# A change to a kernel

A Trainium2 kernel in raw Bass. Each change is traced through the code before it is run; then its result is given, and at the end why.

## The inputs

From the reference program:

~~~python
kernel_name = 'mk_dlrm_tower_d1_rec_r8_5e5980'
~~~

The reference program's inputs, by name, type and shape:

~~~text
r_dense_features: float32 [2048, 128]
ids: int32 [2048, 26]
tbl_0: float32 [1000, 128]
tbl_1: float32 [1250, 128]
tbl_2: float32 [12500, 128]
tbl_3: float32 [125000, 128]
tbl_4: float32 [1000, 128]
tbl_5: float32 [1000, 128]
tbl_6: float32 [12500, 128]
tbl_7: float32 [1250, 128]
tbl_8: float32 [1000, 128]
tbl_9: float32 [12500, 128]
tbl_10: float32 [12500, 128]
tbl_11: float32 [12500, 128]
tbl_12: float32 [1250, 128]
tbl_13: float32 [1000, 128]
tbl_14: float32 [12500, 128]
tbl_15: float32 [1250, 128]
tbl_16: float32 [12500, 128]
tbl_17: float32 [1000, 128]
tbl_18: float32 [12500, 128]
tbl_19: float32 [1250, 128]
tbl_20: float32 [1250, 128]
tbl_21: float32 [1250, 128]
tbl_22: float32 [1250, 128]
tbl_23: float32 [1000, 128]
tbl_24: float32 [1250, 128]
tbl_25: float32 [1000, 128]
W_top1: float32 [607, 512]
b_top1: float32 [512]
W_top2: float32 [512, 256]
b_top2: float32 [256]
W_top3: float32 [256, 1]
~~~

## The kernel

This version passes the check below. Lines that stand in the diff are not repeated here, as marked.

~~~python
from contextlib import ExitStack
import concourse.bass as bass
from concourse import mybir
P = 128
ALU = mybir.AluOpType
ACT = mybir.ActivationFunctionType
F32 = mybir.dt.float32
I32 = mybir.dt.int32
# ... lines 9 to 15 stand in the diff
    N = F + 1
    H1, H2 = w1.shape[1], w2.shape[1]
    M1, M2 = H1 // P, H2 // P
    L2 = M1 * M2
# ... lines 20 to 43 stand in the diff
    KT = 8
# ... lines 45 to 53 stand in the diff
            return ctx.enter_context(nc.sbuf_tensor(name, shape, dt))
        def ps(name, shape):
            return ctx.enter_context(nc.psum_tensor(name, shape, F32))
        def sem(name):
            return ctx.enter_context(nc.semaphore(name))
# ... lines 59 to 65 stand in the diff
        x_lo = sb("x_lo", [P, JG + 1, R], F32R)
        w_hi = sb("w_hi", [P, JG + 1, H1], F32R)
        w_lo = sb("w_lo", [P, JG + 1, H1], F32R)
        w2_sb = sb("w2_sb", [P, M1, H2])
        w3_sb = sb("w3_sb", [P, M2])
        b1_sb = sb("b1_sb", [P, M1])
        b2_sb = sb("b2_sb", [P, M2])
        h1_sb = sb("h1_sb", [P, M1, R])
        h2_sb = sb("h2_sb", [P, M2, R])
        y_sb = sb("y_sb", [P, B // P])
        y_rows = sb("y_rows", [B // P, P])
        ids_all = h1_sb[:, 0:2, :].rearrange("p m r -> p (m r)")[:, 0:B // P * F].bitcast(I32).rearrange(
            "p (t f) -> p t f", f=F)
# ... lines 79 to 102 stand in the diff
        h2_ps = ps("h2_ps", [P, M2, R])
        ids_ps = ps("ids_ps", [P, 512])
        fetch_ps = ps("fetch_ps", [P, 512])
        ones_set = sem("ones_set")
        ident_made = sem("ident_made")
        picks_zero = sem("picks_zero")
        picks_made = sem("picks_made")
# ... lines 110 to 120 stand in the diff
        dense_w_in = sem("dense_w_in")
        mlp_w_in = sem("mlp_w_in")
        dense_w_sum = sem("dense_w_sum")
        x_hi_made = sem("x_hi_made")
        x_lo_made = sem("x_lo_made")
        idx_in = [sem(f"idx_in{v}") for v in range(4)]
        dense_in = [sem(f"dense_in{u}") for u in range(2)]
        gathered = [[sem(f"gathered{u}_{k}") for k in range(NG)] for u in range(2)]
        tiles_begun = sem("tiles_begun")
        transposed = sem("transposed")
        vecs_by_act = sem("vecs_by_act")
        vecs_by_dve = sem("vecs_by_dve")
        ids_spread = sem("ids_spread")
        compared = sem("compared")
        onehot_used = sem("onehot_used")
        fetched = sem("fetched")
        dots_done = sem("dots_done")
        inter_by_act = sem("inter_by_act")
        inter_by_dve = sem("inter_by_dve")
        h1_done = sem("h1_done")
        relu1_done = sem("relu1_done")
        h2_done = sem("h2_done")
        relu2_done = sem("relu2_done")
        y_done = sem("y_done")
        y_kept = sem("y_kept")
        y_turned = sem("y_turned")
        y_ready = sem("y_ready")
# ... lines 148 to 155 stand in the diff
                step((i, 1), (i, 0))
                step((i + 1, 0), (i, 1))
            last_step(PASSES - 1)
        def columns(i, r):
            if isinstance(i, int) and i == PASSES - 1 and r > 0:
                return slice((r - 1) * P, r * P)
            return slice(0, R)
        def h1_half(half, spare):
            return fetch_ps[:].rearrange("p (m r) -> p m r", r=R) if spare and half else h1_ps
        block = ctx.enter_context(nc.Block())
        @block.sync
        def _(sp):
            def load_idx(i, v):
                sp.dma_start(idx[v][:], ids[bass.ds(i * (4 * P) + v * P, P), :]).then_inc(idx_in[v], 16)
            def load_dense(i, v):
                u = v % 2
                sp.dma_start(rows[u][:, 0, :], dense[bass.ds(i * (4 * P) + v * P, P), :]).then_inc(dense_in[u], 16)
            load_idx(0, 0)
            sp.dma_start(ids_all, ids.rearrange("(t p) f -> p t f", p=P)).then_inc(ids_in, 16)
            for v in range(1, 4):
                load_idx(0, v)
            for v in range(2):
# ... lines 178 to 198 stand in the diff
                load_dense(*((i, v + 2) if v < 2 else (i + 1, v - 2)))
                if more:
                    load_idx(i + 1, v)
            with sp.Fori(0, PASSES - 1) as i:
                for v in range(4):
                    refill(i, v, True)
            for v in range(2):
                refill(PASSES - 1, v, False)
            sp.wait_ge(y_ready, 1)
            sp.dma_start(out.rearrange("(t p) o -> t (p o)", p=P), y_rows[:]).then_inc(out_written, 16)
            sp.wait_ge(out_written, 16)
        @block.gpsimd
# ... lines 211 to 223 stand in the diff
            pool.affine_select(out=ident[:], in_=ones[:], compare_op=ALU.is_equal, fill=0.0, base=0,
                               pattern=[[-1, P]], channel_multiplier=1).then_inc(ident_made, 1)
            pool.wait_ge(picks_zero, 1)
            pool.affine_select(out=pick_f, in_=pick_f, compare_op=ALU.not_equal, fill=1.0, base=0,
                               pattern=[[-1, X], [0, P]], channel_multiplier=1).then_inc(picks_made, 1)
            with pool.Fori(0, PASSES) as i:
                for v in range(4):
                    pool.wait_ge(idx_in[v], i * 16 + 16)
                    pool.wait_ge(transposed, i * (4 * NG) + groups_of(v - 1))
                    pool.sem_inc(tiles_begun, 1)
                    gather_tile(v)
        @block.tensor
        def _(pe):
            def transpose_rows(i, v, ks=range(NG), after=lambda k: None):
                u = v % 2
                for k in ks:
                    group = groups[k]
                    kk = v * NG + k
                    n_gathers = len([f for f in group if f])
                    pe.wait_ge(gathered[u][k], i * (32 * n_gathers) + (v // 2 + 1) * 16 * n_gathers)
                    if k == 0:
# ... lines 245 to 252 stand in the diff
            def dots(i, v):
                end = (v + 1) * NG
                vs = vecs[v // 2][:, v % 2]
                pe.wait_ge(vecs_by_act, i * (2 * NG) + (end + 1) // 2 + 1)
                pe.wait_ge(vecs_by_dve, i * (2 * NG) + end // 2 + 1)
                if v % 2 == 0:
                    pe.wait_ge(fetched, i * (2 * X) + (v // 2 + 1) * X)
                if not (isinstance(i, int) and i == 0 and v == 0):
                    pe.wait_ge(inter_by_act, i * (4 * NA) + v * NA)
# ... lines 262 to 292 stand in the diff
                tiles = i * 4 + (r + 1) * 2 if cols == slice(0, R) else i * 4 + r + 2
                bank = h1_half(half, spare)
                for n in some:
                    m, at = divmod(n, 3 * (JG + 1))
# ... lines 297 to 302 stand in the diff
                        pe.wait_ge(fetched, ROUNDS * X)
                    elif n == 0:
                        pe.wait_ge(relu1_done, i * (2 * M1) + r * M1 + M1 // 2)
                    if n == 2 * (JG + 1) and half == 0:
                        pe.wait_ge(x_lo_made, tiles)
                    if at < 2 * (JG + 1):
                        jj, w, x = at // 2, (w_hi, w_lo)[at % 2], x_hi
                    else:
                        jj, w, x = at - 2 * (JG + 1), w_hi, x_lo
                    last = pe.matmul(bank[:, m, cols], w[:, jj, c0:c0 + P], x[:, jj, cols],
                                     start=(at == 0), stop=(at == 3 * (JG + 1) - 1))
                    if n == L1 - 1:
                        last.then_inc(h1_done, 1)
            def layer2(i, r, some):
                cols = columns(i, r)
                for n in some:
                    m, k = n // M1, n % M1
                    if n == 0:
                        pe.wait_ge(relu1_done, i * (2 * M1) + (r + 1) * M1)
                    last = pe.matmul(h2_ps[:, m, cols], w2_sb[:, k, m * P:(m + 1) * P],
                                     h1_sb[:, k, cols], start=(k == 0), stop=(k == M1 - 1))
                    if n == L2 - 1:
                        last.then_inc(h2_done, 1)
            def layer3(i, r):
                pe.wait_ge(relu2_done, i * (2 * M2) + (r + 1) * M2)
                cols = columns(i, r)
                for t in range(cols.start // P, cols.stop // P):
                    for k in range(M2):
                        last = pe.matmul(h1_ps[:, 0, t:t + 1], h2_sb[:, k, t * P:(t + 1) * P], w3_sb[:, k:k + 1],
                                         start=(k == 0), stop=(k == M2 - 1))
                last.then_inc(y_done, 1)
            pe.sem_inc(transposed, groups_of(0))
            pe.wait_ge(ident_made, 1)
            pe.wait_ge(ids_cast, X)
            for n, bank in enumerate((vec_ps[0], vec_ps[1], ids_ps, fetch_ps)):
                for t in range(4):
                    last = pe.transpose(bank[0:X, t * P:(t + 1) * P], ids_f[:, 4 * n + t, :], ident[:])
                last.then_inc(ids_turned, 1)
            pe.wait_ge(ids_ready, 4)
            pe.wait_ge(picks_cast, 1)
            def fetch_first(items_):
# ... lines 344 to 350 stand in the diff
                i, r = now
                v = r * 2
                if prev:
                    spread_ids(i * 2 + r + 1, 0)
# ... lines 355 to 437 stand in the diff
                        copy_vecs(act, nc.scalar.copy, i, v, k, vecs_by_act)
# ... lines 439 to 448 stand in the diff
                act.wait_ge(inter_by_dve, i * (4 * ND) + (v + 1) * ND)
                nc.scalar.copy(x_hi[:, :, (v % 2) * P:(v % 2 + 1) * P], inter[:]).then_inc(x_hi_made, 1)
# ... lines 451 to 456 stand in the diff
                        k = what * (M1 // 2) + m
                        nc.scalar.activation(h1_sb[:, k, cols], bank[:, m, cols], ACT.Relu,
                                             bias=b1_sb[:, k:k + 1]).then_inc(relu1_done, 1)
                else:
                    act.wait_ge(h2_done, i * 2 + r + 1)
                    for m in range(M2):
                        nc.scalar.activation(h2_sb[:, m, cols], h2_ps[:, m, cols], ACT.Relu,
                                             bias=b2_sb[:, m:m + 1]).then_inc(relu2_done, 1)
# ... lines 465 to 497 stand in the diff
                take_products(i, 2)
                rectify(i, 0, 1)
                split_input(i, 2)
# ... lines 501 to 529 stand in the diff
            for k, f in enumerate(SPREAD):
                dve.tensor_copy(ids_f[:, :, k], ids_all[:, :, f - 1]).then_inc(ids_cast, 1)
            dve.wait_ge(rows_counted, 1)
            dve.tensor_copy(row_of[:], row_of_i[:]).then_inc(rows_cast, 1)
            dve.wait_ge(picks_made, 1)
            dve.tensor_copy(pick[:], pick_f).then_inc(picks_cast, 1)
# ... lines 536 to 543 stand in the diff
                dve.tensor_tensor(piece(n, False), staged_piece(n), piece(n, True).bitcast(F32),
                                  ALU.subtract).then_inc(lo_made, 1)
# ... lines 546 to 571 stand in the diff
                dve.tensor_tensor(x_lo[:, :, mine], inter[:], x_hi[:, :, mine].bitcast(F32),
                                  ALU.subtract).then_inc(x_lo_made, 1)
            def keep_y(i, r):
                dve.wait_ge(y_done, i * 2 + r + 1)
                cols = columns(i, r)
                a, n = cols.start // P, (cols.stop - cols.start) // P
                at = i * 4 + r * 2 if n > 1 else i * 4 + 2 + a
                dve.tensor_copy(y_sb[:, bass.ds(at, n)], h1_ps[:, 0, a:a + n]).then_inc(y_kept, 1)
            def step(now, prev):
                i, r = now
# ... lines 582 to 619 stand in the diff
            dve.wait_ge(y_turned, 1)
# ... lines 621 to 636 stand in the diff
    import concourse.bacc as bacc
    from concourse.bass_utils import run_bass_kernel_spmd
    nc = bacc.Bacc("TRN2", target_bir_lowering=False, num_devices=1)
    given = {name: np.ascontiguousarray(inputs[name]) for name in INPUTS}
    given["W_top1_laid"] = lay_out_w1(given["W_top1"])
    arrays, aps = {}, {}
    for name, a in given.items():
        arrays[f"in_{name}"] = a
        aps[name] = nc.dram_tensor(f"in_{name}", a.shape, mybir.dt.from_np(a.dtype), kind="ExternalInput").ap()
    batch = aps["r_dense_features"].shape[0]
    out = nc.dram_tensor("out", (batch, 1), F32, kind="ExternalOutput").ap()
    dlrm_tower(nc, aps["r_dense_features"], aps["ids"], [aps[t] for t in TABLES], aps["W_top1"],
               aps["W_top1_laid"], aps["b_top1"], aps["W_top2"], aps["b_top2"], aps["W_top3"], out)
    r = run_bass_kernel_spmd(nc, [arrays], core_ids=[0])
    return r.results[0]["out"]
~~~

## The check

Each version is built for the chip and then run in the instruction-level simulator with its race detector on. The run must end, and the outputs must be finite and agree with the reference within bounds. A version can fail by a data race, a semaphore race, a deadlock, NaN or inf, wrong values, a read of memory that it has not written, or a refusal by the build. The simulator fills memory that was never written with NaN and refuses most reads of bytes that still belong to an earlier tile.

## Change 1, to the kernel above

~~~diff
--- before.py
+++ after.py
@@ -9,7 +9,9 @@
 F16 = mybir.dt.float16
 U32 = mybir.dt.uint32
 F32R = mybir.dt.float32r
-SPREAD = (5, 6, 9, 24, 26)
+VECTORS = 27
+SPREAD = (5, 6, 9, 14, 18, 24, 26)
+ORDER = [f for f in range(VECTORS) if f not in SPREAD] + list(SPREAD)
 def dlrm_tower(nc, dense, ids, tables, w1, w1_laid, b1, w2, b2, w3, out):
     B, D = dense.shape
     F = len(tables)
@@ -20,24 +22,19 @@
     PAIRS = N * (N - 1) // 2
     R = 2 * P
     ROUNDS = B // R
-    assert D == P and B % (2 * R) == 0 and w1.shape[0] == 2 * D + PAIRS
+    assert D == P and B % (2 * R) == 0 and w1.shape[0] == 2 * D + PAIRS and N == VECTORS
     PASSES = ROUNDS // 2
     Q = 4
     QS = P // Q
-    J = N - 1
-    JG = -(-J // Q)
-    jcount = [min(JG, J - g * JG) for g in range(Q)]
+    COLS = 15
+    JG = -(-COLS // Q)
+    count = [min(JG, COLS - g * JG) for g in range(Q)]
+    SECOND = 14
+    merged = [(max(1, g * JG), min(12, g * JG + JG - 1) - max(1, g * JG) + 1) for g in range(Q)]
     HALF = QS // 2
-    ACT_Q = 3
-    NA, ND = ACT_Q * Q + 1, (Q - ACT_Q) * Q
-    rest = [f for f in range(N) if f not in SPREAD]
-    groups = []
-    for f in rest:
-        g = groups[-1] if groups else None
-        if g and len(g) < 4 and (len(g) == 1 or f - g[-1] == g[1] - g[0]):
-            g.append(f)
-        else:
-            groups.append([f])
+    NA, ND = Q * Q + 1, Q * Q
+    NR = N - len(SPREAD)
+    groups = [list(range(a, min(a + 4, NR))) for a in range(0, NR, 4)]
     NG = len(groups)
     X = len(SPREAD)
     V = tables[SPREAD[0] - 1].shape[0]
@@ -45,9 +42,10 @@
     KP = V // KT
     assert V == KP * KT and KP <= P and all(tables[f - 1].shape[0] == V for f in SPREAD)
     KH = KT // 2
-    EARLY = 3
-    ITEM_AFTER = 4
-    assert X == 5
+    EARLY = 5
+    IN_TILE, BEFORE_DOTS, AFTER_LAYER1, AFTER_LAYER2, AFTER_LAYER3, LAST = [0], [1], [2, 3], [4], [5], [6]
+    ITEM_AFTER = 2
+    assert X == 7
     L1 = M1 // 2 * 3 * (JG + 1)
     with ExitStack() as ctx:
         def sb(name, shape, dt=F32):
@@ -59,7 +57,7 @@
         ident = sb("ident", [P, P])
         ones = sb("ones", [P, P])
         idx = [sb(f"idx{v}", [P, F], I32) for v in range(4)]
-        rows = [sb(f"rows{u}", [P, len(rest), D]) for u in range(2)]
+        rows = [sb(f"rows{u}", [P, NR, D]) for u in range(2)]
         vecs = [sb(f"vecs{s}", [P, 2, P, N]) for s in range(2)]
         inter = sb("inter", [P, JG + 1, P])
         x_hi = sb("x_hi", [P, JG + 1, R], F32R)
@@ -79,24 +77,37 @@
         w_dense2 = sb("w_dense2", [P, H1])
         ids_f = w_dense2[:, 0:B // P * X].rearrange("p (t k) -> p t k", k=X)
         ids_t = sb("ids_t", [X, B], F16)
-        pick_f = inter[0:X, 0:X, :]
+        pick_f = vecs[0][:].rearrange("p t b n -> p (t b n)")[0:X, 0:X * P].rearrange(
+            "p (k q) -> p k q", q=P)
         pick = sb("pick", [X, X, P], F16)
         row_of_i = sb("row_of_i", [P, KT], I32)
         row_of = sb("row_of", [P, KT])
-        stage = [sb(f"stage{s}", [P, KT * D]) for s in range(2)]
-        WP = KT * D // H1
-        N_PIECES = X + (JG + 1) // WP
-        assert KT * D % H1 == 0 and (JG + 1) % WP == 0
         t_hi = sb("t_hi", [P, X, KT, D], F32R)
         t_lo = sb("t_lo", [P, X, KT, D], F32R)
+        mask_i = sb("mask_i", [P, JG], I32)
+        mask_f = sb("mask_f", [P, JG])
+        mask = sb("mask", [P, JG], I32)
+        SIZE = KT * D
+        WP = SIZE // H1
+        W_PIECES = -(-(JG + 1) // WP)
+        N_PIECES = X + W_PIECES
+        IN_VECS = min(X, 2 * P * N // SIZE)
+        assert SIZE % H1 == 0 and X <= IN_VECS + 1 and W_PIECES == 3 and (JG + 1) % WP == 1
+        def places(n):
+            return slice((n - X) * WP, min((n - X + 1) * WP, JG + 1))
         def piece(n, hi):
             if n < X:
                 return (t_hi if hi else t_lo)[0:KP, n].rearrange("p t d -> p (t d)")
-            a = (n - X) * WP
-            return (w_hi if hi else w_lo)[:, a:a + WP, :].rearrange("p j n -> p (j n)")
+            return (w_hi if hi else w_lo)[:, places(n), :].rearrange("p j n -> p (j n)")
         def staged_piece(n):
-            return stage[n % 2][0:KP] if n < X else stage[n % 2][:]
-        onehot = [sb(f"onehot{h}", [P, KH, R], F32R) for h in range(2)]
+            if n < IN_VECS:
+                return vecs[1][:].rearrange("p t b n -> p (t b n)")[0:KP, n * SIZE:(n + 1) * SIZE]
+            if n < X:
+                return w2_sb[:].rearrange("p m n -> p (m n)")[0:KP]
+            if n < N_PIECES - 1:
+                return h1_sb[:].rearrange("p m r -> p (m r)")
+            return h2_sb[:].rearrange("p m r -> p (m r)")
+        onehot = [[sb(f"onehot{b}_{h}", [P, KH, R], F32R) for h in range(2)] for b in range(2)]
         vec_ps = [ps(f"vec_ps{k}", [P, 512]) for k in range(2)]
         dots_ps = ps("dots_ps", [P, 2, 512])
         h1_ps = ps("h1_ps", [P, M1 // 2, R])
@@ -110,11 +121,13 @@
         picks_cast = sem("picks_cast")
         rows_counted = sem("rows_counted")
         rows_cast = sem("rows_cast")
+        mask_begun = sem("mask_begun")
+        mask_steps = sem("mask_steps")
         ids_in = sem("ids_in")
         ids_cast = sem("ids_cast")
         ids_turned = sem("ids_turned")
         ids_ready = sem("ids_ready")
-        staged = [sem(f"staged{s}") for s in range(2)]
+        staged = [sem(f"staged{n}") for n in range(N_PIECES)]
         hi_made = sem("hi_made")
         lo_made = sem("lo_made")
         pads_zero = sem("pads_zero")
@@ -148,8 +161,8 @@
         out_written = sem("out_written")
         def groups_of(tiles):
             return (tiles + 2) * NG
-        def number(i, r, k):
-            return i * (2 * X) + (r + 1) * X + k
+        def item(i, r, k):
+            return i * (2 * X) + (r + 1) * X + k, ((r + 1) * X + k) % 2
         def passes(eng, step, last_step):
             step((0, 0), None)
             with eng.Fori(0, PASSES - 1) as i:
@@ -178,21 +191,25 @@
                 load_dense(0, v)
             for n in range(N_PIECES):
                 if n == X:
+                    sp.wait_ge(ids_cast, X)
                     sp.wait_ge(ids_turned, 4)
                     sp.dma_start(w_dense2[:], w1[D + PAIRS:2 * D + PAIRS, :]).then_inc(dense_w_in, 16)
-                if n >= 2:
-                    sp.wait_ge(hi_made, n - 1)
-                    sp.wait_ge(lo_made, n - 1)
+                if n == X + 1:
+                    sp.wait_ge(hi_made, n)
+                    sp.wait_ge(lo_made, n)
                 if n < X:
                     src = tables[SPREAD[n] - 1].rearrange("(p t) d -> p (t d)", t=KT)
                 else:
-                    src = w1_laid[:, (n - X) * WP * H1:(n - X + 1) * WP * H1]
-                sp.dma_start(staged_piece(n), src).then_inc(staged[n % 2], 16)
-                if n == 1:
+                    src = w1_laid[:, places(n).start * H1:places(n).stop * H1]
+                sp.dma_start(staged_piece(n), src).then_inc(staged[n], 16)
+                if n == X - 1:
                     with nc.allow_non_contiguous_dma(reason="a few hundred numbers, once"):
                         sp.dma_start(b1_sb[:], b1.rearrange("(m p) -> p m", p=P)).then_inc(mlp_w_in, 16)
                         sp.dma_start(b2_sb[:], b2.rearrange("(m p) -> p m", p=P)).then_inc(mlp_w_in, 16)
                         sp.dma_start(w3_sb[:], w3.rearrange("(m p) o -> p (m o)", p=P)).then_inc(mlp_w_in, 16)
+                if n == X:
+                    sp.wait_ge(hi_made, X)
+                    sp.wait_ge(lo_made, X)
                     sp.dma_start(w2_sb[:], w2.rearrange("(m p) n -> p m n", p=P)).then_inc(mlp_w_in, 16)
             def refill(i, v, more):
                 sp.wait_ge(transposed, i * (4 * NG) + groups_of(v + 1))
@@ -211,13 +228,15 @@
         def _(pool):
             def gather_tile(v):
                 for k, group in enumerate(groups):
-                    for f in group:
+                    for s in group:
+                        f = ORDER[s]
                         if f:
                             nc.gpsimd.indirect_dma_start(
-                                out=rows[v % 2][:, rest.index(f), :], out_offset=None, in_=tables[f - 1][:, :],
+                                out=rows[v % 2][:, s, :], out_offset=None, in_=tables[f - 1][:, :],
                                 in_offset=bass.IndirectOffsetOnAxis(ap=idx[v][:, f - 1:f].bitcast(U32), axis=0),
                             ).then_inc(gathered[v % 2][k], 16)
             pool.iota(row_of_i[:], pattern=[[1, KT]], base=0, channel_multiplier=KT).then_inc(rows_counted, 1)
+            pool.iota(mask_i[:], pattern=[[-1, JG]], base=0, channel_multiplier=1).then_inc(mask_begun, 1)
             pool.memset(ones[:], 1.0).then_inc(ones_set, 1)
             pool.memset(pick_f, 0.0).then_inc(picks_zero, 1)
             pool.wait_ge(ones_set, 1)
@@ -245,8 +264,8 @@
                         pe.wait_ge(dense_in[u], i * 32 + (v // 2 + 1) * 16)
                     freed = vecs_by_dve if kk % 2 else vecs_by_act
                     pe.wait_ge(freed, i * (2 * NG) + kk // 2 + 1)
-                    for s, f in enumerate(group):
-                        last = pe.transpose(vec_ps[kk % 2][:, s * P:(s + 1) * P], rows[u][:, rest.index(f), :],
+                    for n, s in enumerate(group):
+                        last = pe.transpose(vec_ps[kk % 2][:, n * P:(n + 1) * P], rows[u][:, s, :],
                                             ident[:])
                     last.then_inc(transposed, 1)
                     after(k)
@@ -262,31 +281,31 @@
                     pe.wait_ge(inter_by_dve, i * (4 * ND) + v * ND)
                 for b in range(P):
                     q, n = b // QS, b % QS
-                    o = (n % HALF) * J
-                    last = pe.matmul(dots_ps[q * 32:q * 32 + N, n // HALF, o:o + J], vs[:, b, :],
-                                     vs[:, b, 1:N], start=True, stop=True)
+                    o = (n % HALF) * N
+                    last = pe.matmul(dots_ps[q * 32:q * 32 + N, n // HALF, o:o + N], vs[:, b, :],
+                                     vs[:, b, :], start=True, stop=True)
                     if n == QS - 1:
                         last.then_inc(dots_done, 1)
             def spread_ids(round_, k):
                 pe.matmul(ids_ps[:, 0:R], pick[:, k, :], ids_t[:, bass.ds(round_ * R, R)],
                           start=True, stop=True).then_inc(ids_spread, 1)
-            def fetch(k, m, for_round, halves=(0, 1)):
+            def fetch(k, m, buf, for_round, halves=(0, 1)):
                 for h in halves:
-                    if h == 0:
+                    pe.wait_ge(compared, m * 2 + h + 1)
+                    if h == 0 and not (isinstance(m, int) and m == 0):
+                        pe.wait_ge(fetched, m)
+                    if h == 0 and k < X - 1:
                         pe.wait_ge(compared, m * 2 + 2)
-                        if not (isinstance(m, int) and m == 0):
-                            pe.wait_ge(fetched, m)
+                        spread_ids(for_round, k + 1)
                     for t in range(KH):
                         for part in (t_hi, t_lo):
-                            last = pe.matmul(fetch_ps[:, 0:R], part[0:KP, k, h * KH + t, :], onehot[h][0:KP, t, :],
+                            last = pe.matmul(fetch_ps[:, 0:R], part[0:KP, k, h * KH + t, :], onehot[buf][h][0:KP, t, :],
                                              start=(h == 0 and t == 0 and part is t_hi),
                                              stop=(h == 1 and t == KH - 1 and part is t_lo))
                     last.then_inc(onehot_used, 1)
-                    if h == 0 and k < X - 1:
-                        spread_ids(for_round, k + 1)
             def fetch_items(i, r, ks, halves=(0, 1)):
                 for k in ks:
-                    fetch(k, number(i, r, k), i * 2 + r + 1, halves)
+                    fetch(k, *item(i, r, k), i * 2 + r + 1, halves)
             def layer1(i, r, half, some=range(L1)):
                 cols = columns(i, r)
                 spare = isinstance(i, int) and i == PASSES - 1
@@ -297,6 +316,7 @@
                     c0 = (half * (M1 // 2) + m) * P
                     if n == 0 and half == 0:
                         pe.wait_ge(lo_made, N_PIECES)
+                        pe.wait_ge(mlp_w_in, 64)
                         pe.wait_ge(x_hi_made, tiles)
                         pe.wait_ge(y_kept, i * 2 + r + 1)
                     elif n == 0 and spare:
@@ -344,7 +364,7 @@
                 for k in items_:
                     pe.wait_ge(hi_made, k + 1)
                     pe.wait_ge(lo_made, k + 1)
-                    fetch(k, k, 0)
+                    fetch(k, k, k % 2, 0)
             def shares(k, n):
                 return range((k - 1) * n // (NG - 1), k * n // (NG - 1)) if k else range(0)
             def step(now, prev):
@@ -355,83 +375,82 @@
                     def with_layer1(k):
                         layer1(*prev, 0, shares(k, L1))
                         if k == ITEM_AFTER:
-                            fetch_items(i, r, [0])
+                            fetch_items(i, r, IN_TILE)
                     transpose_rows(i, v, after=with_layer1)
-                    fetch_items(i, r, [1])
+                    fetch_items(i, r, BEFORE_DOTS)
                     dots(i, v)
                     layer1(*prev, 1)
-                    fetch_items(i, r, [2])
+                    fetch_items(i, r, AFTER_LAYER1)
                     transpose_rows(i, v + 1, after=lambda k: layer2(*prev, shares(k, L2)))
-                    fetch_items(i, r, [3])
+                    fetch_items(i, r, AFTER_LAYER2)
                     layer3(*prev)
+                    fetch_items(i, r, AFTER_LAYER3)
                 else:
                     spread_ids(0, 0)
                     fetch_first(range(EARLY))
                     transpose_rows(i, v)
                     fetch_first(range(EARLY, X))
                     spread_ids(1, 0)
-                    fetch_items(i, r, [0, 1])
                     dots(i, v)
+                    fetch_items(i, r, IN_TILE + BEFORE_DOTS + AFTER_LAYER1)
                     transpose_rows(i, v + 1)
-                    fetch_items(i, r, [2, 3])
+                    fetch_items(i, r, AFTER_LAYER2 + AFTER_LAYER3)
                 dots(i, v + 1)
-                fetch_items(i, r, [4])
+                fetch_items(i, r, LAST)
             def last_step(i):
                 transpose_rows(i, 2, after=lambda k: layer1(i, 0, 0, shares(k, L1)))
                 dots(i, 2)
+                transpose_rows(i, 3, [0])
                 layer1(i, 0, 1)
-                transpose_rows(i, 3, range(2))
+                transpose_rows(i, 3, [1])
                 layer2(i, 0, range(L2))
                 layer3(i, 0)
                 layer1(i, 1, 0)
-                transpose_rows(i, 3, range(2, 4))
+                transpose_rows(i, 3, [2])
                 layer1(i, 1, 1)
-                transpose_rows(i, 3, range(4, NG), after=lambda k: layer2(
-                    i, 1, range((k - 4) * L2 // (NG - 4), (k - 3) * L2 // (NG - 4))))
+                transpose_rows(i, 3, range(3, NG - 1))
+                layer2(i, 1, range(L2))
                 layer3(i, 1)
+                transpose_rows(i, 3, [NG - 1])
                 dots(i, 3)
                 layer1(i, 2, 0)
                 layer1(i, 2, 1)
                 layer2(i, 2, range(L2))
                 layer3(i, 2)
-            pe.wait_ge(mlp_w_in, 64)
             passes(pe, step, last_step)
             pe.wait_ge(y_kept, ROUNDS + 2)
             pe.transpose(h2_ps[0:B // P, 0, 0:P], y_sb[:], ident[:]).then_inc(y_turned, 1)
         def copy_vecs(eng, copy, i, v, k, done):
             kk = v * NG + k
-            group = groups[k]
-            n = len(group)
-            step = group[1] - group[0] if n > 1 else 1
+            a, n = groups[k][0], len(groups[k])
             eng.wait_ge(transposed, i * (4 * NG) + groups_of(0) + kk + 1)
-            copy(vecs[v // 2][:, v % 2, :, group[0]:group[-1] + 1:step].rearrange("p b f -> p f b"),
+            copy(vecs[v // 2][:, v % 2, :, a:a + n].rearrange("p b f -> p f b"),
                  vec_ps[kk % 2][:, 0:n * P].rearrange("p (f b) -> p f b", f=n)).then_inc(done, 1)
-        def copy_inter(copy, q, g, done):
-            n = jcount[g]
-            src = dots_ps[q * 32:q * 32 + N, :, 0:HALF * J].rearrange(
-                "p h (s j) -> p j h s", j=J)[:, g * JG:g * JG + n]
-            dst = inter[g * 32:g * 32 + N, 0:n, q * QS:(q + 1) * QS].rearrange("p j (h s) -> p j h s", h=2)
-            copy(dst, src).then_inc(done, 1)
+        def products_of(q, a, n):
+            return dots_ps[q * 32:q * 32 + N, :, 0:HALF * N].rearrange(
+                "p h (s j) -> p j h s", j=N)[:, a:a + n]
+        def inter_of(q, g, a, n):
+            return inter[g * 32:g * 32 + N, a:a + n, q * QS:(q + 1) * QS].rearrange("p j (h s) -> p j h s", h=2)
         @block.scalar
         def _(act):
             def copy_fetched(slot, k, m):
                 act.wait_ge(onehot_used, m * 2 + 2)
-                nc.scalar.copy(vecs[slot][:, :, :, SPREAD[k]],
+                nc.scalar.copy(vecs[slot][:, :, :, NR + k],
                                fetch_ps[:, 0:R].rearrange("p (t b) -> p t b", t=2)).then_inc(fetched, 1)
             def copy_items(i, r, ks):
                 for k in ks:
-                    copy_fetched((r + 1) % 2, k, number(i, r, k))
+                    copy_fetched((r + 1) % 2, k, item(i, r, k)[0])
             act.sem_inc(vecs_by_act, 1)
             def split(n):
-                act.wait_ge(staged[n % 2], 16 * (n // 2 + 1))
+                act.wait_ge(staged[n], 16)
                 if n == N_PIECES - 1:
                     act.wait_ge(dense_w_sum, 1)
                 nc.scalar.copy(piece(n, True), staged_piece(n)).then_inc(hi_made, 1)
-            for n in range(X + 2):
-                if n < X:
-                    split(n)
-                if 2 <= n < EARLY + 2:
+            for n in range(X):
+                split(n)
+                if n >= 2:
                     copy_fetched(0, n - 2, n - 2)
+            assert X - 2 == EARLY
             def take_vectors(i, v, ks=range(NG)):
                 for k in ks:
                     if (v * NG + k) % 2 == 0:
@@ -439,10 +458,11 @@
             def take_products(i, v):
                 if not (isinstance(i, int) and i == 0 and v == 0):
                     act.wait_ge(x_lo_made, i * 4 + v)
-                for q in range(ACT_Q):
+                for q in range(Q):
                     act.wait_ge(dots_done, i * (4 * Q) + v * Q + q + 1)
                     for g in range(Q):
-                        copy_inter(nc.scalar.copy, q, g, inter_by_act)
+                        nc.scalar.copy(inter_of(q, g, 0, count[g]),
+                                       products_of(q, g * JG, count[g])).then_inc(inter_by_act, 1)
                 nc.scalar.copy(inter[:, JG, :], vecs[v // 2][:, v % 2, :, 0]).then_inc(inter_by_act, 1)
             def split_input(i, v):
                 act.wait_ge(inter_by_act, i * (4 * NA) + (v + 1) * NA)
@@ -451,6 +471,7 @@
             def rectify(i, r, what):
                 cols = columns(i, r)
                 if what < 2:
+                    act.wait_ge(mlp_w_in, 64)
                     act.wait_ge(h1_done, i * 4 + r * 2 + what + 1)
                     bank = h1_half(what, isinstance(i, int) and i == PASSES - 1)
                     for m in range(M1 // 2):
@@ -465,33 +486,36 @@
             def step(now, prev):
                 i, r = now
                 v = r * 2
-                take_vectors(i, v)
                 if prev:
-                    copy_items(i, r, [0])
+                    take_vectors(i, v, range(ITEM_AFTER + 2))
+                    copy_items(i, r, IN_TILE)
+                    take_vectors(i, v, range(ITEM_AFTER + 2, NG))
                     rectify(*prev, 0)
-                    copy_items(i, r, [1])
+                    copy_items(i, r, BEFORE_DOTS)
                 else:
+                    take_vectors(i, v)
                     for k in range(EARLY, X):
                         copy_fetched(0, k, k)
-                    copy_items(i, r, [0, 1])
+                    split(X)
+                    act.wait_ge(lo_made, X)
                 take_products(i, v)
                 if prev:
                     rectify(*prev, 1)
                 split_input(i, v)
                 if prev:
-                    copy_items(i, r, [2])
+                    copy_items(i, r, AFTER_LAYER1)
                 else:
-                    for n in range(X, N_PIECES):
-                        split(n)
+                    copy_items(i, r, IN_TILE + BEFORE_DOTS + AFTER_LAYER1)
                 take_vectors(i, v + 1)
                 if prev:
                     rectify(*prev, 2)
-                    copy_items(i, r, [3])
                 else:
-                    copy_items(i, r, [2, 3])
+                    for n in range(X + 1, N_PIECES):
+                        split(n)
+                copy_items(i, r, AFTER_LAYER2 + AFTER_LAYER3)
                 take_products(i, v + 1)
                 split_input(i, v + 1)
-                copy_items(i, r, [4])
+                copy_items(i, r, LAST)
             def last_step(i):
                 take_vectors(i, 2)
                 rectify(i, 0, 0)
@@ -501,29 +525,31 @@
                 take_vectors(i, 3, range(2))
                 rectify(i, 0, 2)
                 rectify(i, 1, 0)
-                take_vectors(i, 3, range(2, 4))
                 rectify(i, 1, 1)
-                take_vectors(i, 3, range(4, NG))
+                take_vectors(i, 3, range(2, NG))
                 rectify(i, 1, 2)
                 take_products(i, 3)
                 split_input(i, 3)
                 for what in range(3):
                     rectify(i, 2, what)
-            act.wait_ge(mlp_w_in, 64)
             act.wait_ge(pads_zero, 1)
             passes(act, step, last_step)
         @block.vector
         def _(dve):
-            def compare(m, halves=(0, 1)):
+            def compare(m, buf, halves=(0, 1)):
                 for h in halves:
                     if h == 0:
                         dve.wait_ge(ids_spread, m + 1)
-                    if not (isinstance(m, int) and m == 0):
-                        dve.wait_ge(onehot_used, m * 2 - 1 + h)
+                    if not (isinstance(m, int) and m < 2):
+                        dve.wait_ge(onehot_used, m * 2 - 3 + h)
                     dve.tensor_tensor(
-                        onehot[h][0:KP], ids_ps[0:KP, 0:R].rearrange("p (o r) -> p o r", o=1).to_broadcast([KP, KH, R]),
+                        onehot[buf][h][0:KP],
+                        ids_ps[0:KP, 0:R].rearrange("p (o r) -> p o r", o=1).to_broadcast([KP, KH, R]),
                         row_of[0:KP, h * KH:(h + 1) * KH].rearrange("p (t o) -> p t o", o=1).to_broadcast([KP, KH, R]),
                         ALU.is_equal).then_inc(compared, 1)
+            def compare_items(i, r, ks):
+                for k in ks:
+                    compare(*item(i, r, k))
             dve.sem_inc(vecs_by_dve, 1)
             dve.sem_inc(y_kept, 1)
             dve.wait_ge(ids_in, 16)
@@ -536,8 +562,19 @@
             for n, bank in enumerate((vec_ps[0], vec_ps[1], ids_ps, fetch_ps)):
                 dve.wait_ge(ids_turned, n + 1)
                 dve.tensor_copy(ids_t[:, n * 512:(n + 1) * 512], bank[0:X, :]).then_inc(ids_ready, 1)
+            dve.wait_ge(mask_begun, 1)
+            dve.tensor_copy(mask_f[:], mask_i[:]).then_inc(mask_steps, 1)
+            dve.wait_ge(mask_steps, 1)
+            for g in range(Q):
+                mine = slice(g * 32, (g + 1) * 32)
+                dve.tensor_scalar(mask_f[mine], mask_f[mine], -float(g * (32 + JG) + SECOND // 2), None,
+                                  ALU.add).then_inc(mask_steps, 1)
+            dve.wait_ge(mask_steps, Q + 1)
+            dve.tensor_tensor(mask_f[:], mask_f[:], mask_f[:], ALU.mult).then_inc(mask_steps, 1)
+            dve.wait_ge(mask_steps, Q + 2)
+            dve.tensor_scalar(mask[:], mask_f[:], 40.0, None, ALU.is_gt).then_inc(mask_steps, 1)
+            dve.wait_ge(mask_steps, Q + 3)
             dve.wait_ge(rows_cast, 1)
-            dve.wait_ge(picks_cast, 1)
             dve.memset(inter[:], 0.0).then_inc(pads_zero, 1)
             def split(n):
                 dve.wait_ge(hi_made, n + 1)
@@ -546,26 +583,29 @@
             for k in range(X):
                 split(k)
                 if k < EARLY:
-                    compare(k)
-            def split_weights():
-                for n in range(X, N_PIECES):
+                    compare(k, k % 2)
+            def split_weights(pieces):
+                for n in pieces:
                     if n == N_PIECES - 1:
                         dve.wait_ge(dense_w_in, 16)
-                        dve.wait_ge(staged[n % 2], 16 * (n // 2 + 1))
-                        dense_part = stage[n % 2][:, (WP - 1) * H1:WP * H1]
+                        dve.wait_ge(staged[n], 16)
+                        dense_part = staged_piece(n)
                         dve.tensor_tensor(dense_part, dense_part, w_dense2[:], ALU.add).then_inc(dense_w_sum, 1)
                     split(n)
             def take_vectors(i, v, ks=range(NG)):
                 for k in ks:
                     if (v * NG + k) % 2 == 1:
                         copy_vecs(dve, dve.tensor_copy, i, v, k, vecs_by_dve)
-            def take_products(i, v):
-                if not (isinstance(i, int) and i == 0 and v == 0):
-                    dve.wait_ge(x_lo_made, i * 4 + v)
-                for q in range(ACT_Q, Q):
-                    dve.wait_ge(dots_done, i * (4 * Q) + v * Q + q + 1)
-                    for g in range(Q):
-                        copy_inter(dve.tensor_copy, q, g, inter_by_dve)
+            def merge_products(i, v):
+                for q in range(Q):
+                    dve.wait_ge(inter_by_act, i * (4 * NA) + v * NA + (q + 1) * Q)
+                    for g, (c, n) in enumerate(merged):
+                        a = c - g * JG
+                        dve.copy_predicated(
+                            inter_of(q, g, a, n),
+                            mask[g * 32:g * 32 + N, a:a + n].rearrange("p (j h s) -> p j h s", h=1, s=1).to_broadcast(
+                                [N, n, 2, HALF]),
+                            products_of(q, c + SECOND, n)).then_inc(inter_by_dve, 1)
             def split_input(i, v):
                 dve.wait_ge(x_hi_made, i * 4 + v + 1)
                 mine = slice((v % 2) * P, (v % 2 + 1) * P)
@@ -582,38 +622,41 @@
                 v = r * 2
                 if prev:
                     take_vectors(i, v, range(0, 2))
-                    compare(number(i, r, 0), [0])
+                    compare(*item(i, r, 0), [0])
                     take_vectors(i, v, range(2, 4))
-                    compare(number(i, r, 0), [1])
+                    compare(*item(i, r, 0), [1])
                     take_vectors(i, v, range(4, NG))
-                    compare(number(i, r, 1))
-                    compare(number(i, r, 2))
+                    compare_items(i, r, [1, 2])
+                    merge_products(i, v)
+                    compare_items(i, r, [3, 4])
+                    take_vectors(i, v + 1)
+                    split_input(i, v)
+                    compare_items(i, r, [5])
+                    keep_y(*prev)
+                    compare_items(i, r, [6])
                 else:
                     take_vectors(i, v)
-                    for m in range(EARLY, X + 3):
-                        compare(m)
-                take_products(i, v)
-                if not prev:
+                    for m in range(EARLY, X + 1):
+                        compare(m, m % 2)
+                    split_weights([X])
+                    merge_products(i, v)
                     split_input(i, v)
-                    split_weights()
-                take_vectors(i, v + 1)
-                compare(number(i, r, 3))
-                if prev:
-                    split_input(i, v)
-                compare(number(i, r, 4))
-                if prev:
-                    keep_y(*prev)
-                take_products(i, v + 1)
+                    compare_items(i, r, [1, 2, 3, 4])
+                    take_vectors(i, v + 1)
+                    split_weights(range(X + 1, N_PIECES))
+                    compare_items(i, r, [5, 6])
+                merge_products(i, v + 1)
                 split_input(i, v + 1)
             def last_step(i):
                 take_vectors(i, 2)
-                take_products(i, 2)
+                merge_products(i, 2)
                 take_vectors(i, 3, range(2))
                 split_input(i, 2)
                 keep_y(i, 0)
-                take_vectors(i, 3, range(2, NG))
+                take_vectors(i, 3, range(2, NG - 1))
                 keep_y(i, 1)
-                take_products(i, 3)
+                take_vectors(i, 3, [NG - 1])
+                merge_products(i, 3)
                 split_input(i, 3)
                 keep_y(i, 2)
             passes(dve, step, last_step)
@@ -621,16 +664,25 @@
             dve.tensor_copy(y_rows[:], h2_ps[0:B // P, 0, 0:P]).then_inc(y_ready, 1)
 TABLES = [f"tbl_{f}" for f in range(26)]
 INPUTS = ["r_dense_features", "ids", *TABLES, "W_top1", "b_top1", "W_top2", "b_top2", "W_top3"]
+def columns_of_pairs():
+    pairs = {}
+    for c in range(15):
+        for i in range(VECTORS):
+            if 0 < (i - c) % VECTORS <= 13:
+                pairs[i, c] = c
+            elif 1 <= c <= 12 and i != c + 14:
+                pairs[i, c] = c + 14
+    assert len({frozenset(p) for p in ((i, j) for (i, _), j in pairs.items())}) == len(pairs) == 351
+    return pairs
 def lay_out_w1(w1):
     import numpy as np
-    n, d, quadrants = 27, 128, 4
-    places = -(-(n - 1) // quadrants)
-    laid = np.zeros((128, places + 1, w1.shape[1]), w1.dtype)
-    for i in range(n - 1):
-        for j in range(i + 1, n):
-            g, jj = divmod(j - 1, places)
-            laid[32 * g + i, jj] = w1[d + i * n - i * (i + 1) // 2 + j - i - 1]
-    laid[:, places] = w1[:d]
+    n, d, quadrants = VECTORS, 128, 4
+    laid = np.zeros((128, 5, w1.shape[1]), w1.dtype)
+    for (i, c), j in columns_of_pairs().items():
+        g, jj = divmod(c, 4)
+        a, b = sorted((ORDER[i], ORDER[j]))
+        laid[32 * g + i, jj] = w1[d + a * n - a * (a + 1) // 2 + b - a - 1]
+    laid[:, 4] = w1[:d]
     return laid.reshape(128, -1)
 def kernel(**inputs):
     import numpy as np
~~~

### Trace

1. The hunks in order.
   - Header: `SPREAD` grows to 7, `ORDER` is added.
   - Constants: `COLS = 15`, JG=4, `merged`, NA=17, ND=16, NR=20, groups of four slots, so NG=5.
   - `EARLY=5`, item lists, `ITEM_AFTER` 4 to 2.
   - Buffers: `pick_f` moves into vecs[0]; `stage` is removed, with staging in vecs[1], w2_sb, h1_sb and h2_sb; the mask tiles are new; `onehot` gets two buffers.
   - Semaphores: `mask_begun`, `mask_steps`, one `staged` per piece; `item` replaces `number`.
   - SP: new waits around the pieces, w2 load moved. Pool: slot order, `mask_i` iota.
   - PE: full 27-column dots, `fetch` with a buffer, new step order.
   - ACT: all four quadrants of products, new item positions. DVE: mask, `merge_products`, new compare order. Host: new weight layout.

2. Staging sizes. ids_turned covers 16 tiles, so B=2048, R=256. KT·D=1024 fits w2_sb exactly if H1=512 and H2=256, and then WP=2, W_PIECES=3, N_PIECES=10. IN_VECS = min(7, 6912//1024) = 6. Pieces 0 to 5 lie in vecs[1], 6 in w2_sb, 7 and 8 in h1_sb, 9 in h2_sb.
   - Does piece 7 overwrite `ids_all`? `sp.wait_ge(ids_cast, X)` closes that.
   - Piece 8 over piece 7: hi_made and lo_made ≥ 8.
   - The w2 load over piece 6: both ≥ 7.
   - vecs[1] is first rewritten by ACT items after `act.wait_ge(lo_made, X)`.

3. `pick_f` in vecs[0]: the first overwrite is ACT's `copy_fetched(0, 0, 0)`. That needs onehot_used 2 from the PE, which passed `pe.wait_ge(picks_cast, 1)`. The removed DVE wait on picks_cast protected `inter`, which no longer holds the picks.

4. The mask. Partition 32g+i, column jj gives i - (4g+jj) - 7, that is i-c-7. Squared above 40 means i-c ≥ 14 or i-c ≤ 0. The layout puts pair (i, c+14) exactly there for c in 1..12; the excluded i=c+14 has weight zero. Pairs: 15·13 + 12·13 = 351. Values agree. `merged` gives counts 3, 4, 4, 1 and reads columns 15 to 26 of 27. After the first, which waits on `mask_begun`, each DVE step of the mask stands behind a wait on `mask_steps`.

5. `merge_products` reads quadrant q of `dots_ps` after inter_by_act reaches v·17+(q+1)·4, so ACT has finished that quadrant and is at another one. The PSUM page of the Trainium skill says engines collide per bank and 32-partition quadrant, so a different quadrant is clean. The copy's mask and output share start partition 32g, and only one tensor input is in PSUM. ACT's `split_input` waits for inter_by_dve before reading.

6. One-hot buffers. Item m reuses the buffer of m-2; half h needs onehot_used 2(m-2)+h+1 = 2m-3+h, as written. `item` parity: 14i is even, so ((r+1)·7+k)%2 equals m%2.

7. First step, run by hand. PE: fetch 0..4, transposes of tile 0, fetch 5, 6, `spread_ids(1, 0)`, dots, items m=7..10, tile 1, m=11, 12, dots, m=13. DVE: compares 5, 6, 7 after tile 0's copies, split 7, merge, compares 8..11, copies of tile 1, splits 8 and 9, compares 12, 13. ACT: copies 5, 6, split 7, products, copies 7..10, tile 1, splits 8, 9, copies 11, 12, products, copy 13.
   Compare 8 needs spread 9, issued in fetch(7) after compared 16, already reached. ACT's split 9 needs dense_w_sum, which DVE gives after split 8, and that needs only hi_made 9. Everything advances; the step ends with compared at 28.

8. First trip of the loop: i=0, `step((0, 1), (0, 0))`, v=2. The PE transposes k=0, 1, 2 of tile 2 (kk=10, 11, 12), calling `after(k)` after each. `transposed` began at groups_of(0)=10, tiles 0 and 1 added 10, and these add 3: 23.
   At k=2, `if k == ITEM_AFTER: fetch_items(i, r, IN_TILE)` runs item 0, m=14, before transposing k=3.

9. Question: can that fetch complete before k=3 is transposed? The new `fetch` first does `pe.wait_ge(compared, m * 2 + h + 1)`, which is 29. Then, since k=0 < 6, it does `pe.wait_ge(compared, m * 2 + 2)`, which is 30. So both compare halves must be done before the PE goes on. The h=1 pass asks for 30 as well, so the early spread is not the only place that needs it.

10. What DVE does in this step:
   `take_vectors(i, v, range(0, 2))`, `compare(*item(i, r, 0), [0])`, `take_vectors(i, v, range(2, 4))`, `compare(*item(i, r, 0), [1])`.
   DVE takes odd kk. In range(0, 2) that is k=1, kk=11, needing transposed ≥ 10+11+1=22: met. Half 0 is compared; compared becomes 29. In range(2, 4) k=2 is kk=12, skipped; k=3 is kk=13, and `copy_vecs` waits for transposed ≥ 10+13+1=24.

11. Only the PE raises `transposed` beyond 23, by transposing k=3, and in program order that stands after the fetch now waiting for compared 30. Compared 30 comes only from DVE's half 1, which stands after the copy waiting for transposed 24. The VectorE queue is strict FIFO by the Trainium skill's TensorE page, so half 1 cannot pass the copy. A closed cycle.

12. Could another increment break it? `transposed` has PE's initial `sem_inc` of 10, already counted, and one per group. `compared` is raised only in `compare`. The later `take_vectors(range(4, NG))` and ACT's `range(ITEM_AFTER + 2)` do not help: ACT only copies kk=10 and 12, then waits for onehot_used 30. In the old code ITEM_AFTER was 4, so k=3 had been transposed before the fetch. The same numbers recur at v=0, where kk=3 is odd too.

13. Remaining places, briefly. The last step's order (k=0 to 4 of tile 3 between layers) is consistent: kk=15, 17, 19 go to DVE and 16, 18 to ACT, each freed by an earlier copy. It is not reached. The weights' wait `mlp_w_in` 64 is the full total of four loads.

14. Weighing: one fault was found, independent of schedule, in the first looped step: PE waits for compared 30, DVE for transposed 24, each held by the other. No earlier race or bad read appeared in the first step. The forecast is a hang on the first trip of the loop.

Verdict before the run: it deadlocks (chance of passing: 3 in 100).

### Result

The version deadlocked.

~~~text
DeadlockException: Deadlock detected!
simulate(): machine quiescent with 41 timeline(s) still parked — deadlock:
  core 0 I-1182: parked on SemWait { wait: SyncWait { sync_type: semaphore, id: 152, ant_name: Some("compared"), wait_mode: sem_ge_reg, wait_value: None, wait_reg: Some("PE_tmp_1179") }, receive_overhead_ns: 29 }
  core 0 I-1201: parke
~~~

## Trying a fix

Steps 9 to 11 found this: the message's parked `compared` wait, core 0 I-1182 with register `PE_tmp_1179`, is likely the PE's wait for 30 at item 14. The entry after I-1201 is cut; step 11's `transposed` wait for 24 would be its counterpart.

~~~diff
--- before.py
+++ after.py
@@ -623,8 +623,6 @@
                 if prev:
                     take_vectors(i, v, range(0, 2))
-                    compare(*item(i, r, 0), [0])
-                    take_vectors(i, v, range(2, 4))
-                    compare(*item(i, r, 0), [1])
-                    take_vectors(i, v, range(4, NG))
+                    compare(*item(i, r, 0))
+                    take_vectors(i, v, range(2, NG))
                     compare_items(i, r, [1, 2])
                     merge_products(i, v)
~~~

Both halves of item 14 now precede the copy of kk=13. They need `ids_spread` 15, issued before the transposes, and `onehot_used` 25 and 26, finished with item 12. The PE can reach `compared` 30 and transpose k=3. Later items keep their order, and the last step's alternation of kk=15 to 19 counts out. A race in the looped steps, hidden by the stop, remains the main risk. Chance of passing: 86 in 100.

The patched version passed the check.

The pass confirms that the wait cycle was the fault and that the looped steps and the last step have no second one that the check finds; the race feared in the forecast did not appear. The patched version was not run on a chip. The patch cures the fault and keeps `ITEM_AFTER = 2`. It gives up copying kk=13 between the two halves of the compare. `ITEM_AFTER = 3` would be another place to mend, untried.

## Why change 1 failed

The rule that decides the case is in the code: no wait may depend on an increment that stands behind that same wait, whether by one engine's program order or through the waits of other engines. The earlier kernel had the same split compare, but `ITEM_AFTER = 4` let the PE transpose k=3 before it fetched. These are program waits in engine order, so a chip would hang too (not run).

The trace in hindsight. The forecast was right. Steps 8 to 11 decided it and hold. Step 12 rightly excludes other increments and names the old `ITEM_AFTER` of 4 as the protection. Steps 4, 5 and 13, on the mask, the merge and the last step, were not settled by the run that deadlocked. The patched version kept that code and passed, which agrees with them as far as the check reaches. No second fault showed.

To carry over. When a change moves work on one in-order engine earlier relative to a stream of tiles, recount for each loop step which increments precede its waits, and check that nothing in the other engines' code ahead of the increments that the moved work needs waits, directly or through another engine, for an increment that now comes after that work.
